# Row numbers for the node gathers copied on chip by the scalar engine, and a per-round pacing semaphore for the layer gathers

A Trainium2 kernel in raw Bass, reviewed for correctness before it was run.

## The reference

~~~python
import numpy as np
import jax
import jax.numpy as jnp
def _softmax(x, axis=-1):
    return jax.nn.softmax(x, axis=axis)
def _gelu(x):
    return jax.nn.gelu(x, approximate=True)
def _silu(x):
    return jax.nn.silu(x)
def _sigmoid(x):
    return jax.nn.sigmoid(x)
def _layernorm(x, axis=-1, eps=1e-05):
    m = jnp.mean(x, axis=axis, keepdims=True)
    v = jnp.var(x, axis=axis, keepdims=True)
    return (x - m) / jnp.sqrt(v + eps)
def _scatter_add(tgt, idx, src, axis=0):
    return tgt.at[idx].add(src)
def _segment_sum(src, seg, n):
    return jax.ops.segment_sum(src, seg, n)
kernel_name = 'mk_gnn_preln_d2_gnn_r8_b230d1'
def setup_inputs(seed: int=0):
    np.random.seed(seed)
    _w = jnp.asarray
    def _rec_inputs():
        import jax
        import jax.numpy as jnp
        _gk = jax.random.key(seed)
        x = 7.22e-05 + 1 * jax.random.normal(jax.random.fold_in(_gk, 1), (6250, 256), jnp.float32)
        src = jax.random.randint(jax.random.fold_in(_gk, 2), (100000,), 0, 6250, jnp.int32)
        dst = jax.random.randint(jax.random.fold_in(_gk, 3), (100000,), 0, 6250, jnp.int32)
        _o = jnp.argsort(dst, stable=True)
        src = src[_o]
        dst = dst[_o]
        edge_type_64 = jax.random.randint(jax.random.fold_in(_gk, 12), (100000,), 0, 64, jnp.int32)
        return (x, src, dst, edge_type_64)
    x, src, dst, edge_type_64 = _rec_inputs()
    def _L0_gnn_setup():
        import jax, jax.numpy as jnp
        import numpy as np
        import math
        N = 4096
        E = N * 16
        D = 256
        H = 8
        DH = 32
        TD = H * DH
        FFN = 1024
        L = 2
        EPS = 1e-05
        def _layernorm(x, g, b):
            mu = jnp.mean(x, axis=-1, keepdims=True)
            var = jnp.mean(jnp.square(x - mu), axis=-1, keepdims=True)
            return (x - mu) * jax.lax.rsqrt(var + EPS) * g + b
        key = jax.random.key(seed)
        ks = jax.random.split(key, 16)
        w = lambda k, *s: jax.random.normal(k, s, dtype=jnp.float32) * 0.02
        return {'x': jax.random.normal(ks[0], (N, D), dtype=jnp.float32), 'edge_index': jax.random.randint(ks[1], (2, E), 0, N, dtype=jnp.int64).astype(jnp.int32), 'w_in': w(ks[2], D, D), 'b_in': jnp.zeros((D,), jnp.float32), 'ln1_g': jnp.ones((L, D), jnp.float32), 'ln1_b': jnp.zeros((L, D), jnp.float32), 'ln2_g': jnp.ones((L, D), jnp.float32), 'ln2_b': jnp.zeros((L, D), jnp.float32), 'wq': w(ks[3], L, D, TD), 'bq': jnp.zeros((L, TD), jnp.float32), 'wk': w(ks[4], L, D, TD), 'bk': jnp.zeros((L, TD), jnp.float32), 'wv': w(ks[5], L, D, TD), 'bv': jnp.zeros((L, TD), jnp.float32), 'wo': w(ks[6], L, TD, D), 'bo': jnp.zeros((L, D), jnp.float32), 'w1': w(ks[7], L, D, FFN), 'b1': jnp.zeros((L, FFN), jnp.float32), 'w2': w(ks[8], L, FFN, D), 'b2': jnp.zeros((L, D), jnp.float32)}
    _L0_gnn_all = _L0_gnn_setup()
    _L0_gnn_in = {k: v for k, v in _L0_gnn_all.items() if k in ('w_in', 'b_in', 'ln1_g', 'ln1_b', 'ln2_g', 'ln2_b', 'wq', 'bq', 'wk', 'bk', 'wv', 'bv', 'wo', 'bo', 'w1', 'b1', 'w2', 'b2')}
    del _L0_gnn_all
    def _L1_gnn_setup():
        import jax, jax.numpy as jnp
        import numpy as np
        N_NODES = 6250
        N_EDGES = 62500
        IN_DIM = 256
        HID = 64
        HEADS = 4
        N_REL = 64
        key = jax.random.key(seed)
        ks = jax.random.split(key, 16)
        s = 0.02
        return {'node_features': jax.random.normal(ks[0], (N_NODES, IN_DIM), jnp.float32), 'edge_index': jax.random.randint(ks[1], (2, N_EDGES), 0, N_NODES, jnp.int32), 'edge_relations': jax.random.randint(ks[2], (N_EDGES,), 0, N_REL, jnp.int32), 'query_emb': jax.random.normal(ks[3], (IN_DIM,), jnp.float32), 'Wq': jax.random.normal(ks[4], (IN_DIM, HID * HEADS), jnp.float32) * s, 'bq': jnp.zeros((HID * HEADS,), jnp.float32), 'Wk': jax.random.normal(ks[5], (IN_DIM, HID * HEADS), jnp.float32) * s, 'bk': jnp.zeros((HID * HEADS,), jnp.float32), 'Wv': jax.random.normal(ks[6], (IN_DIM, HID * HEADS), jnp.float32) * s, 'bv': jnp.zeros((HID * HEADS,), jnp.float32), 'rel_w': jax.random.normal(ks[7], (N_REL, HID), jnp.float32) * s, 'Wo': jax.random.normal(ks[8], (HID * HEADS, IN_DIM), jnp.float32) * s, 'bo': jnp.zeros((IN_DIM,), jnp.float32), 'gamma': jnp.ones((IN_DIM,), jnp.float32), 'beta': jnp.zeros((IN_DIM,), jnp.float32)}
    _L1_gnn_all = _L1_gnn_setup()
    _L1_gnn_in = {k: v for k, v in _L1_gnn_all.items() if k in ('query_emb', 'Wq', 'bq', 'Wk', 'bk', 'Wv', 'bv', 'rel_w', 'Wo', 'bo', 'gamma', 'beta')}
    del _L1_gnn_all
    return {'x': x, 'src': src, 'dst': dst, 'edge_type_64': edge_type_64, 'L0_gnn_w_in': _L0_gnn_in['w_in'], 'L0_gnn_b_in': _L0_gnn_in['b_in'], 'L0_gnn_ln1_g': _L0_gnn_in['ln1_g'], 'L0_gnn_ln1_b': _L0_gnn_in['ln1_b'], 'L0_gnn_ln2_g': _L0_gnn_in['ln2_g'], 'L0_gnn_ln2_b': _L0_gnn_in['ln2_b'], 'L0_gnn_wq': _L0_gnn_in['wq'], 'L0_gnn_bq': _L0_gnn_in['bq'], 'L0_gnn_wk': _L0_gnn_in['wk'], 'L0_gnn_bk': _L0_gnn_in['bk'], 'L0_gnn_wv': _L0_gnn_in['wv'], 'L0_gnn_bv': _L0_gnn_in['bv'], 'L0_gnn_wo': _L0_gnn_in['wo'], 'L0_gnn_bo': _L0_gnn_in['bo'], 'L0_gnn_w1': _L0_gnn_in['w1'], 'L0_gnn_b1': _L0_gnn_in['b1'], 'L0_gnn_w2': _L0_gnn_in['w2'], 'L0_gnn_b2': _L0_gnn_in['b2'], 'L1_gnn_query_emb': _L1_gnn_in['query_emb'], 'L1_gnn_Wq': _L1_gnn_in['Wq'], 'L1_gnn_bq': _L1_gnn_in['bq'], 'L1_gnn_Wk': _L1_gnn_in['Wk'], 'L1_gnn_bk': _L1_gnn_in['bk'], 'L1_gnn_Wv': _L1_gnn_in['Wv'], 'L1_gnn_bv': _L1_gnn_in['bv'], 'L1_gnn_rel_w': _L1_gnn_in['rel_w'], 'L1_gnn_Wo': _L1_gnn_in['Wo'], 'L1_gnn_bo': _L1_gnn_in['bo'], 'L1_gnn_gamma': _L1_gnn_in['gamma'], 'L1_gnn_beta': _L1_gnn_in['beta']}
def reference(x, src, dst, edge_type_64, L0_gnn_w_in, L0_gnn_b_in, L0_gnn_ln1_g, L0_gnn_ln1_b, L0_gnn_ln2_g, L0_gnn_ln2_b, L0_gnn_wq, L0_gnn_bq, L0_gnn_wk, L0_gnn_bk, L0_gnn_wv, L0_gnn_bv, L0_gnn_wo, L0_gnn_bo, L0_gnn_w1, L0_gnn_b1, L0_gnn_w2, L0_gnn_b2, L1_gnn_query_emb, L1_gnn_Wq, L1_gnn_bq, L1_gnn_Wk, L1_gnn_bk, L1_gnn_Wv, L1_gnn_bv, L1_gnn_rel_w, L1_gnn_Wo, L1_gnn_bo, L1_gnn_gamma, L1_gnn_beta):
    import jax
    import jax.numpy as jnp
    def _L0_gnn_ref(x, edge_index, w_in, b_in, ln1_g, ln1_b, ln2_g, ln2_b, wq, bq, wk, bk, wv, bv, wo, bo, w1, b1, w2, b2):
        import jax, jax.numpy as jnp
        import numpy as np
        import math
        N = 4096
        E = N * 16
        D = 256
        H = 8
        DH = 32
        TD = H * DH
        FFN = 1024
        L = 2
        EPS = 1e-05
        def _layernorm(x, g, b):
            mu = jnp.mean(x, axis=-1, keepdims=True)
            var = jnp.mean(jnp.square(x - mu), axis=-1, keepdims=True)
            return (x - mu) * jax.lax.rsqrt(var + EPS) * g + b
        n = x.shape[0]
        src0, dst0 = (edge_index[0], edge_index[1])
        deg = jax.ops.segment_sum(jnp.ones_like(src0, jnp.float32), dst0, num_segments=n)
        ar = jnp.arange(n, dtype=src0.dtype)
        src = jnp.concatenate([src0, ar])
        dst = jnp.concatenate([dst0, ar])
        h = x @ w_in + b_in
        scale = 1.0 / math.sqrt(DH)
        for l in range(L):
            xn = _layernorm(h, ln1_g[l], ln1_b[l])
            q = (xn @ wq[l] + bq[l]).reshape(n, H, DH)
            k = (xn @ wk[l] + bk[l]).reshape(n, H, DH)
            v = (xn @ wv[l] + bv[l]).reshape(n, H, DH)
            scores = jnp.einsum('ehd,ehd->eh', q[dst], k[src]) * scale
            m = jax.ops.segment_max(scores, dst, num_segments=n)
            ex = jnp.exp(scores - m[dst])
            z = jax.ops.segment_sum(ex, dst, num_segments=n)
            attn = ex / z[dst]
            agg = jax.ops.segment_sum(attn[:, :, None] * v[src], dst, num_segments=n)
            agg = jnp.where((deg > 0)[:, None, None], agg, 0.0)
            h = h + agg.reshape(n, TD) @ wo[l] + bo[l] * jnp.where(deg > 0, 1.0, 1.0)[:, None] * 0 + agg.reshape(n, TD) @ wo[l] * 0
            h = h - agg.reshape(n, TD) @ wo[l]
            h = h + (agg.reshape(n, TD) @ wo[l] + bo[l]) - bo[l] * 0
            xn2 = _layernorm(h, ln2_g[l], ln2_b[l])
            ffn = jax.nn.gelu(xn2 @ w1[l] + b1[l], approximate=False) @ w2[l] + b2[l]
            h = h + ffn
        return h
    def _L1_gnn_ref(node_features, edge_index, edge_relations, query_emb, Wq, bq, Wk, bk, Wv, bv, rel_w, Wo, bo, gamma, beta):
        import jax, jax.numpy as jnp
        import numpy as np
        N_NODES = 6250
        N_EDGES = 62500
        IN_DIM = 256
        HID = 64
        HEADS = 4
        N_REL = 64
        N = node_features.shape[0]
        D = rel_w.shape[1]
        H = Wq.shape[1] // D
        enh = node_features + 0.1 * query_emb[None, :]
        Q = (enh @ Wq + bq).reshape(N, H, D)
        K = (enh @ Wk + bk).reshape(N, H, D)
        V = (enh @ Wv + bv).reshape(N, H, D)
        src, dst = (edge_index[0], edge_index[1])
        rel = rel_w[edge_relations]
        mod_k = K[src] + 0.2 * rel[:, None, :]
        scores = jnp.einsum('ehd,ehd->eh', Q[dst], mod_k) / D ** 0.5
        seg_max = jax.ops.segment_max(scores, dst, num_segments=N)
        ex = jnp.exp(scores - seg_max[dst])
        denom = jax.ops.segment_sum(ex, dst, num_segments=N)
        w = ex / denom[dst]
        agg = jax.ops.segment_sum(w[:, :, None] * V[src], dst, num_segments=N)
        deg = jax.ops.segment_sum(jnp.ones((src.shape[0],), jnp.float32), dst, num_segments=N)
        msgs = jnp.where(deg[:, None, None] > 0, agg, V)
        out = msgs.reshape(N, H * D) @ Wo + bo
        x = out + node_features
        mu = jnp.mean(x, axis=-1, keepdims=True)
        var = jnp.var(x, axis=-1, keepdims=True)
        return (x - mu) / jnp.sqrt(var + 1e-05) * gamma + beta
    edge_index = jnp.stack([src, dst])
    h = jnp.maximum(_layernorm(x, axis=-1), 0.0)
    x = x + _L0_gnn_ref(h, edge_index, L0_gnn_w_in, L0_gnn_b_in, L0_gnn_ln1_g, L0_gnn_ln1_b, L0_gnn_ln2_g, L0_gnn_ln2_b, L0_gnn_wq, L0_gnn_bq, L0_gnn_wk, L0_gnn_bk, L0_gnn_wv, L0_gnn_bv, L0_gnn_wo, L0_gnn_bo, L0_gnn_w1, L0_gnn_b1, L0_gnn_w2, L0_gnn_b2)
    h = jnp.maximum(_layernorm(x, axis=-1), 0.0)
    x = x + _L1_gnn_ref(h, edge_index, edge_type_64, L1_gnn_query_emb, L1_gnn_Wq, L1_gnn_bq, L1_gnn_Wk, L1_gnn_bk, L1_gnn_Wv, L1_gnn_bv, L1_gnn_rel_w, L1_gnn_Wo, L1_gnn_bo, L1_gnn_gamma, L1_gnn_beta)
    return x
_drawn_inputs = setup_inputs
def setup_inputs(seed=0):
    import zlib
    import numpy as np
    out = dict(_drawn_inputs(seed))
    spreads = {'L0_gnn_b_in': (0.0, 0.1),
     'L0_gnn_ln1_g': (1.0, 0.6),
     'L0_gnn_ln1_b': (0.0, 0.484),
     'L0_gnn_ln2_g': (1.0, 0.2),
     'L0_gnn_ln2_b': (0.0, 0.424),
     'L0_gnn_bq': (0.0, 0.8),
     'L0_gnn_bk': (0.0, 2.0),
     'L0_gnn_bv': (0.0, 0.1),
     'L0_gnn_bo': (0.0, 0.1),
     'L0_gnn_b1': (0.0, 0.1),
     'L0_gnn_b2': (0.0, 0.1),
     'L1_gnn_bq': (0.0, 2.0),
     'L1_gnn_bk': (0.0, 2.0),
     'L1_gnn_bv': (0.0, 0.295),
     'L1_gnn_bo': (0.0, 0.1),
     'L1_gnn_gamma': (1.0, 0.2),
     'L1_gnn_beta': (0.0, 0.1)}
    factors = {'L0_gnn_wq': 8.0,
     'L0_gnn_wk': 8.0,
     'L1_gnn_query_emb': 7.698,
     'L1_gnn_Wq': 8.0,
     'L1_gnn_Wk': 8.0,
     'L1_gnn_rel_w': 200.0}
    for name, (base, spread) in spreads.items():
        noise = np.random.default_rng([zlib.crc32(name.encode()), seed]).standard_normal(out[name].shape)
        drawn = base * np.exp(spread * noise) if base else spread * noise
        out[name] = jnp.asarray(drawn.astype(out[name].dtype))
    for name, factor in factors.items():
        out[name] = (out[name] * factor).astype(out[name].dtype)
    return out
~~~

## The kernel before

This version passed the check below.

Parts that the change does not touch are left out, as marked.

~~~python
from contextlib import ExitStack, nullcontext
import numpy as np
import concourse.bass as bass
from concourse import mybir
F32 = mybir.dt.float32
I32 = mybir.dt.int32
BF16 = mybir.dt.bfloat16
ALU = mybir.AluOpType
ACT = mybir.ActivationFunctionType
AX_X = mybir.AxisListType.X
P = 128
N = 6250
E = 100000
D = 256
F = 1024
NB = -(-N // P)
NPAD = NB * P
KD = D // P
KF = F // P
HB = 16
EP = -(-E // P // HB) * HB
EPAD = EP * P
CH = 4
CPS = 6
W = CH * CPS
KMAX = NB + E // W
TYPES = 64
GROUPS = W * TYPES // 512
CLASSES = 64
BIG = 3e38
EPS = 1e-5
REC = 5 * D
AT_K, AT_V, AT_Q, AT_H, AT_X = (n * D for n in range(5))
OUT_RING = 3
LANDED = 16 * CH
BESIDE = 2
META_RING = 4
PACKED = 8
WORD = 256
PARTIAL_FROM = 3
NODES_AT = 32
SLOTS_AT = 34
LATER_AT = 41
assert EP == HB * NB and NB == 49
HEADS = [8, 8, 4]
RING = 4
SETTLED = []
DEPTH = 3
SCATTER_LAG = 5
STORE_LAG = 6
LIGHT = 9
# ... lines 52 to 60 left out
class Passed:
    def __init__(self, eng, semaphore, by=1):
        self.eng, self.semaphore, self.by = eng, semaphore, by
        self.count = eng.alloc_register()
        eng.reg_mov(self.count, 0)
    def wait(self):
        self.eng.reg_add(self.count, self.count, self.by)
        self.eng.wait_ge(self.semaphore, self.eng.snap(self.count, min_val=1))
# ... lines 69 to 82 left out
def build(nc, x, src, dst, edge_type_64, w, out):
    with ExitStack() as ctx:
        def sb(name, shape, dt=F32):
            return ctx.enter_context(nc.sbuf_tensor(name, shape, dt))
        def pb(name, shape, dt=F32):
            return ctx.enter_context(nc.psum_tensor(name, shape, dt))
        def sem(name):
            return ctx.enter_context(nc.semaphore(name))
        def dram(name, shape, dt=F32):
            return nc.dram_tensor(name, shape, dt).ap()
# ... lines 93 to 208 left out
        EW = EP + W
# ... lines 210 to 232 left out
        BIASES = B_ALL // D
        bias_rest = carve(D)[0:BIASES]
        bias_part = carve(3 * D, BF16).rearrange("p (n d) -> p n d", n=3)[0:BIASES]
        GR = 7
        GC = CLASSES * NB // GR
# ... lines 238 to 332 left out
        class Blocks:
# ... lines 334 to 339 left out
            def next(self, b):
# ... lines 341 to 351 left out
                return last, before[0], earlier, before[1]
            def slots(self):
                return nc.s_assert_within(self.eng.snap((self.word // PACKED) % (WORD // PACKED)), 0, W,
                                          skip_runtime_bounds_check_because="a round has no more slots")
# ... lines 356 to 367 left out
        def later_number(q):
            return nc.s_assert_within(q, 0, KMAX - NB - 1, skip_runtime_bounds_check_because="all rounds but the blocks' first are at most one per W edges")
        def round_number(k):
            return nc.s_assert_within(k, 0, KMAX - 1, skip_runtime_bounds_check_because="a block has a round per W edges of its fullest node at most")
        def behind(b, lag):
# ... lines 373 to 414 left out
        with nc.Block() as block:
            @block.sync
            def _(sp):
                def load_x(i):
                    rows = N - (NB - 1) * P if isinstance(i, int) and i == NB - 1 else P
                    if not isinstance(i, int) or i >= RING:
                        sp.wait_ge(p_xna, i - RING + 1)
                        settle(sp)
                    if not isinstance(i, int) or i:
                        sp.wait_ge(p_x, 16 * i)
                        settle(sp)
                    at = slice(i * P, i * P + rows) if isinstance(i, int) else bass.ds(i * P, P)
                    sp.dma_start(flat(x_in[0:rows, one(i % RING), :]), x[at, :]).then_inc(p_x, 16)
                def store_record(i):
                    sp.wait_ge(p_rec, i + 1)
# ... lines 430 to 445 left out
                def store_later(j):
                    earlier, before_j = later.next(j)
                    with sp.If(earlier > 0):
                        with sp.Fori(0, earlier) as r:
                            q = later_number(before_j + r)
                            sp.wait_ge(p_slot, q + 1)
                            sp.dma_start(slot_index[bass.ds(q + NB, 1)].rearrange("a p w -> p (a w)"),
                                         flat(idx[:, one(q % 2), :])).then_inc(p_slotst, 16)
                            sp.dma_start(slot_meta[bass.ds(q + NB, 1)].rearrange("a p w -> p (a w)"),
                                         flat(meta[:, one(q % 2), :])).then_inc(p_slotst, 16)
                            sp.wait_ge(p_slotst, 32 * (q + 1))
                            settle(sp)
# ... lines 458 to 466 left out
                for to, of in first_loads:
                    sp.dma_start(to, of, allow_slow_non_contiguous=True).then_inc(t_w_first, 16)
                load_x(1)
                sp.wait_ge(t_split, 1)
# ... lines 471 to 484 left out
                for to, of in small_loads:
                    sp.dma_start(to, of, allow_slow_non_contiguous=True).then_inc(t_rel, 16)
                for to, of in later_loads:
                    sp.dma_start(to, of, allow_slow_non_contiguous=True).then_inc(t_w, 16)
                with sp.Fori(NB // 2 + 1, NODES_AT) as t:
                    iteration(t)
                iteration(NODES_AT)
                sp.wait_ge(t_scat, 16 * NB)
                sp.dma_start(node_rank[:, 0:NB, :], node_table.rearrange("(b p) c -> p b c", p=P)).then_inc(t_nodes, 16)
                iteration(NODES_AT + 1)
                sp.wait_ge(t_bt, 1)
# ... lines 496 to 522 left out
            def _(pool):
                def gather_later(earlier):
                    with pool.If(earlier > 0):
                        with pool.Fori(0, earlier):
                            asked.wait()
                            settle(pool)
                            pool.indirect_dma_start(
                                window_later[:], None, windows, bass.IndirectOffsetOnAxis(ap=window_at_later[:], axis=0),
                                bounds_check=EPAD - 1, oob_is_err=False).then_inc(p_win_later, 16)
                        pool.nop()
                nc.gpsimd.iota(iota_i, pattern=[[1, P]], base=0, channel_multiplier=0).then_inc(t_iota, 1)
                nc.gpsimd.iota(part_i, pattern=[[1, 1]], base=0, channel_multiplier=1).then_inc(t_iota, 1)
                nc.gpsimd.iota(payload[:, :, 0:1], pattern=[[P, NB], [1, 1]], base=0,
                               channel_multiplier=1).then_inc(t_iota, 1)
# ... lines 537 to 557 left out
            def _(dve):
# ... lines 559 to 648 left out
                def relations():
# ... lines 650 to 662 left out
                    nc.vector.memset(rec_in[:, :, AT_X:AT_X + D], 0.0)
                def nodes():
                    dve.wait_ge(t_nodes, 16)
                    settle(dve)
# ... lines 667 to 698 left out
                def later_rounds(j):
                    earlier, before_j = later.next(j)
                    with dve.If(earlier > 0):
# ... lines 702 to 705 left out
                        with dve.Fori(0, earlier) as r:
# ... lines 707 to 709 left out
                            nc.vector.tensor_copy(window_at_later[:], round_at[:, 0:1]).then_inc(p_wat_later, 1)
                            landed.wait()
                            settle(dve)
                            with dve.If(q >= 2):
                                stored.wait()
                                settle(dve)
                            m = flat(meta[:, one(q % 2), :])
# ... lines 717 to 719 left out
                            chain(nc.vector.tensor_scalar(m[:, 0:W], valid[:], 0.5, BIG, ALU.subtract, ALU.mult))
                            nc.vector.tensor_copy(flat(idx[:, one(q % 2), :]), index_f[:]).then_inc(p_slot, 1)
                            dve.wait_ge(p_slot, q + 1)
                            settle(dve)
# ... lines 724 to 727 left out
                def iteration(t):
# ... lines 729 to 738 left out
                    if exists(t - 2):
                        if not isinstance(t, int) or t - 2 >= RING:
                            dve.wait_ge(p_recst, 32 * (t - 1 - RING))
                            settle(dve)
                        dve.wait_ge(p_h, t - 1)
# ... lines 744 to 799 left out
            def _(act):
                def record(i):
                    act.wait_ge(p_qkv, i + 1)
                    nc.scalar.copy(part(i, 0, 2), ps_kv)
                    nc.scalar.copy(part(i, 2, 3), ps_q[:, 0:D]).then_inc(p_rec, 1)
                def windows_of(c, u):
                    if not isinstance(c, int) or c >= 2:
# ... lines 807 to 814 left out
                def iteration(t):
# ... lines 816 to 829 left out
                    if exists(t - 1):
                        act.wait_ge(p_ta, t)
                        nc.scalar.copy(xnaT[:], ps_t).then_inc(p_taT, 1)
                    if exists(t - 4):
                        record(t - 4)
# ... lines 835 to 865 left out
            def _(pe):
# ... lines 867 to 872 left out
                def degree_sums():
                    pe.wait_ge(t_deg, 1)
                    nc.tensor.matmul(ps_big[:, 0, 0:NB], below, deg, start=True, stop=True).then_inc(t_pre, 1)
                    nc.tensor.matmul(ps_big[:, 1, 0:NB], ones_f, deg, start=True, stop=True).then_inc(t_pre, 1)
                def class_groups():
                    pe.wait_ge(t_member, 1)
                    for g in range(GR):
# ... lines 880 to 883 left out
                        pe.matmul(ps_big[:, 1, 0:GC], ones_b, member[:, g * GC:(g + 1) * GC], start=True,
                                  stop=True).then_inc(t_grp, 1)
                def turn_degrees():
                    pe.wait_ge(t_degr, 1)
# ... lines 888 to 922 left out
                with pe.Fori(5, NB // 4) as t:
                    iteration(t, lambda: histogram(t * 4, 0))
                    for q in range(1, 4):
                        histogram(t * 4 + q, q % 2)
                iteration(NB // 4)
                histogram(NB - 1, 0)
                iteration(NB // 4 + 1)
                degree_sums()
                iteration(NB // 4 + 2)
                class_groups()
                with pe.Fori(NB // 4 + 3, NODES_AT) as t:
                    iteration(t)
                iteration(NODES_AT)
                turn_degrees()
                with pe.Fori(NODES_AT + 1, NB) as t:
                    iteration(t)
                for t in range(NB, NB + 4):
                    iteration(t)
        moved_by_dma = ("idx", "meta", *(f"kv{c}" for c in range(CPS)), "rec", "recx", "recst", "scat", "wload", "nodes")
        of_round = ("mul", "score", "relk", "round")
        of_block = (*of_round, "start", "last", "zsum", "norm", "evened", "residual", "stats2", "scale1")
        between = {name: sem(name) for name in (*of_block,
            "to_exp", "exped", "scaled", "weighted", "summed", "acc",
            "second", "scale2", "aggTs", "w", "var1", "sd1", "var2", "sd2", "rs1", "xn1", "xT1", "xTs1", "f1", "g", "f2", "rs2", "xn2", "xT2", "xTs2", "qkv", "recq", "types", "typesT", "typesTs", "pairs", "away", "onehot", "relp", "relrow", "outx",
            "used", "taken", "query", "node", "zinit", "pause")}
        numbers = sorted(handle.num for handle in between.values())
        assert numbers[-1] - numbers[0] == len(numbers) - 1
        for l in range(3):
            H = HEADS[l]
            DH = D // H
            scale = 1.0 / float(np.sqrt(DH))
            typed = l == 2
            by_rec = 16
            kept = AT_K if l == 0 else AT_V
            s = dict(between, **{name: sem(f"l{l}_{name}") for name in moved_by_dma})
            if l:
                with nc.Block() as block:
                    @block.gpsimd
                    def _(pool):
                        pool.sem_clear(range(numbers[0], numbers[-1] + 1))
            kv_sem = [s[f"kv{c}"] for c in range(CPS)]
            scw = sc[:, 0:W * H]
            smw = sm[:, 0:(W + 1) * H]
# ... lines 966 to 997 left out
            with nc.Block() as block:
                @block.sync
                def _(sp):
                    def load_feed_forward():
                        sp.dma_start(w_1, of_rows(w["L0_gnn_w1"][l])).then_inc(s["wload"], 16)
                        sp.dma_start(w_2, of_rows(w["L0_gnn_w2"][l])).then_inc(s["wload"], 16)
                    looked_up, scored = Passed(sp, s["to_exp"]), Passed(sp, s["scaled"])
                    released = Passed(sp, s["outx"])
                    def load_slots(k, row):
                        with sp.If(k >= 2):
                            looked_up.wait()
                            settle(sp)
                        with sp.If(k >= 1):
                            sp.wait_ge(s["idx"], 16 * k)
                            settle(sp)
                        sp.dma_start(flat(idx[:, one(k % 2), :]),
                                     slot_index[one(row)].rearrange("a p w -> p (a w)")).then_inc(s["idx"], 16)
                        with sp.If(k >= META_RING):
                            scored.wait()
                            settle(sp)
                        with sp.If(k >= 1):
                            sp.wait_ge(s["meta"], 16 * k)
                            settle(sp)
                        sp.dma_start(flat(meta[:, one(k % META_RING), :]),
                                     slot_meta[one(row)].rearrange("a p w -> p (a w)")).then_inc(s["meta"], 16)
                    def load_record(b):
                        def load(a, z, of):
                            sp.dma_start(flat(rec_in[:, one(b % RING), a:z]), of).then_inc(s["rec"], 16)
                        with sp.If(b >= RING):
                            released.wait()
                            settle(sp)
                        with sp.If(b >= 1):
                            sp.wait_ge(s["rec"], by_rec * b)
                            settle(sp)
                        row = rec_dram[l][one(b)].rearrange("a p n -> p (a n)")
                        load(AT_K, AT_X, row) if l == 1 else load(AT_V, REC, row)
                    def load_nodes(b):
                        with sp.If(b >= RING):
                            gathered.wait()
                            settle(sp)
                        with sp.If(b >= 1):
                            sp.wait_ge(s["nodes"], 16 * b)
                            settle(sp)
                        sp.dma_start(node_at[:, one(b % RING)], node_rows[one(b)].rearrange("a p c -> p (a c)"),
                                     allow_slow_non_contiguous=True).then_inc(s["nodes"], 16)
                    def store_record(b):
                        recorded.wait()
                        settle(sp)
                        with sp.If(b >= 1) if not isinstance(b, int) else nullcontext():
                            stored.wait()
                            settle(sp)
                        sp.dma_start(rec_dram[l + 1][one(b)].rearrange("a p n -> p (a n)"),
                                     flat(rec_out[:, one(b % OUT_RING), kept:kept + 4 * D])).then_inc(s["recst"], 16)
                    recorded = Passed(sp, s["recq"])
                    stored, gathered = Passed(sp, s["recst"], 16), Passed(sp, s["recx" if l else "rec"], 16)
                    blocks = Blocks(sp)
                    with sp.Fori(0, NB) as b:
                        if not typed:
                            load_nodes(b)
                            with sp.If(b >= STORE_LAG):
                                store_record(behind(b, STORE_LAG))
                                sp.nop()
                        _, _, earlier, rounds_before = blocks.next(b)
                        load_slots(round_number(rounds_before), b)
                        if l:
                            load_record(b)
                        if not typed:
                            with sp.If(b < 1):
                                load_feed_forward()
                                sp.nop()
                        with sp.If(earlier > 0):
                            with sp.Fori(0, earlier) as j:
                                load_slots(round_number(rounds_before + j + 1),
                                           round_number(rounds_before + j - b + NB))
                            sp.nop()
                    if not typed:
                        for b in range(NB - STORE_LAG, NB):
                            store_record(b)
                        stored.wait()
                        settle(sp)
                @block.gpsimd
                def _(pool):
                    summed, recorded = Passed(pool, s["summed"]), Passed(pool, s["recq"])
                    scattered = Passed(pool, s["scat"], 16)
                    paused = Passed(pool, s["pause"])
                    pool.sem_inc(s["pause"], 1)
                    def scatter(b):
                        def do(u):
                            if typed:
                                to, of = out, rec_out[:, u, 0:D]
                            else:
                                to, of = kv_dram[l + 1], rec_out[:, u, AT_K:AT_K + 2 * D]
                            pool.indirect_dma_start(
                                to, bass.IndirectOffsetOnAxis(ap=scatter_to[:, u:u + 1], axis=0), of, None,
                                bounds_check=N - 1, oob_is_err=False).then_inc(s["scat"], 16)
                        recorded.wait()
                        settle(pool)
                        with pool.If(b >= 1) if not isinstance(b, int) else nullcontext():
                            scattered.wait()
                            settle(pool)
                        pick(pool, b % OUT_RING, do, range(OUT_RING))
                    def gather_nodes(b):
                        landed = s["recx" if l else "rec"]
                        def do(u):
                            to, of = (rec_in[:, u, AT_X:REC], x) if l else (rec_in[:, u, AT_K:AT_X], rec_by_node)
                            pool.indirect_dma_start(
                                to, None, of, bass.IndirectOffsetOnAxis(ap=node_at[:, u:u + 1], axis=0),
                                bounds_check=N - 1, oob_is_err=False).then_inc(landed, 16)
                        with pool.If(b >= RING):
                            released.wait()
                            settle(pool)
                        with pool.If(b >= 1):
                            pool.wait_ge(landed, 16 * b)
                            settle(pool)
                        pool.wait_ge(s["nodes"], 16 * (b + 1))
                        settle(pool)
                        pick(pool, b % RING, do, range(RING))
                    def gather_round(u, k, slots_left):
                        def gather(c, slots):
                            for slot in range(c * CH, c * CH + slots):
                                pool.indirect_dma_start(
                                    kv[:, u * W + slot, :], None, kv_dram[l],
                                    bass.IndirectOffsetOnAxis(ap=idx[:, u, slot:slot + 1], axis=0)).then_inc(
                                        kv_sem[c], 16 if slot < c * CH + slots - 1 else 16 * (CH - slots + 1))
                                if not typed:
                                    paused.wait()
                                    settle(pool)
                                    nc.gpsimd.memset(pause[:], 0.0).then_inc(s["pause"], 1)
                        def free(c):
                            pool.wait_ge(s["used"], k * CPS + c + 1)
                            settle(pool)
                            pool.wait_ge(s["taken"], k * CPS + c + 1)
                            settle(pool)
                        def some(c):
                            with pool.If(slots_left > c * CH + 1):
                                with pool.If(slots_left > c * CH + 2):
                                    gather(c, 3)
                                    pool.nop()
                                with pool.Else():
                                    gather(c, 2)
                                    pool.nop()
                                pool.nop()
                            with pool.Else():
                                gather(c, 1)
                                pool.nop()
                        free(0)
                        gather(0, CH)
                        for c in range(1, CPS):
                            with pool.If(slots_left > c * CH):
                                free(c)
                                if c < PARTIAL_FROM:
                                    gather(c, CH)
                                else:
                                    with pool.If(slots_left >= (c + 1) * CH):
                                        gather(c, CH)
                                        pool.nop()
                                    with pool.Else():
                                        some(c)
                                        pool.nop()
                                pool.nop()
                            pool.nop()
                    released = Passed(pool, s["outx" if l else "var1"])
                    blocks = Blocks(pool)
                    with pool.Fori(0, NB) as b:
# ... lines 1162 to 1169 left out
                        with pool.Fori(0, earlier + 1) as j:
                            k = round_number(rounds_before + j)
                            slots_left = pool.snap((earlier - j) * W + slots, min_val=0, max_val=KMAX * W)
                            pool.wait_ge(s["idx"], 16 * (k + 1))
                            settle(pool)
                            pick(pool, k % 2, lambda u: gather_round(u, k, slots_left))
                            pool.nop()
                    for b in range(NB - SCATTER_LAG, NB):
                        scatter(b)
                    scattered.wait()
                    settle(pool)
                @block.vector
                def _(dve):
# ... lines 1183 to 1187 left out
                    def landed(c):
                        landings[c].wait()
                        dve.sem_inc(s["taken"], 1)
                    def scores(k, filled, meanwhile=lambda: None, half=None):
# ... lines 1192 to 1264 left out
                    def maxima(step, k, filled):
                        dve.wait_ge(s["meta"], 16 * (k + 1))
                        settle(dve)
                        dve.wait_ge(s["start"], 1 if typed else 2)
# ... lines 1269 to 1363 left out
                    def row_free(b):
                        if not isinstance(b, int) or b >= OUT_RING:
                            with nullcontext() if isinstance(b, int) else dve.If(b >= OUT_RING):
                                scattered.wait()
                                settle(dve)
                                stored.wait()
                                settle(dve)
                                dve.nop()
                    def second(b):
# ... lines 1373 to 1378 left out
                        else:
                            nc.vector.tensor_tensor(h1[:], h1[:], ps_w[:, D:2 * D], ALU.add).then_inc(s["second"], 1)
                            dve.wait_ge(s["second"], b + 1)
                            settle(dve)
                            dve.wait_ge(s["recx"], 16 * (b + 1))
                            settle(dve)
                            nc.vector.tensor_tensor(flat(to[:, :, AT_X:AT_X + D]), h1[:], x_in,
# ... lines 1386 to 1498 left out
                def _(act):
                    def sum_out(k):
                        act.wait_ge(s["summed"], k + 1)
                        nc.scalar.copy(acc[:], ps_acc[:, 0:D]).then_inc(s["acc"], 1)
                    def free_unused(k, filled):
                        act.wait_ge(s["summed"], k + 1)
# ... lines 1505 to 1513 left out
                    def take_sums(rounds):
                        act.wait_ge(s["summed"], rounds)
                        nc.scalar.copy(aggT[:], ps_accT).then_inc(s["aggTs"], 1)
                    def query_row(b):
                        act.wait_ge(s["rec"], by_rec * (b + 1))
                        settle(act)
                        nc.scalar.copy(ps_query, flat(rec_in[:, one(b % RING), AT_Q:AT_Q + D])).then_inc(s["query"], 1)
                    def exp_round(k, upcoming=None):
                        act.wait_ge(s["to_exp"], k + 1)
# ... lines 1523 to 1526 left out
                    def match_types(k):
                        act.wait_ge(s["meta"], 16 * (k + 1))
                        settle(act)
                        nc.scalar.copy(types[:], flat(meta[:, one(k % META_RING), W:2 * W])).then_inc(s["types"], 1)
                        act.wait_ge(s["typesT"], k + 1)
                        nc.scalar.copy(typesT, ps_types).then_inc(s["typesTs"], 1)
                        def away(g):
                            act.wait_ge(s["pairs"], k * GROUPS + g + 1)
# ... lines 1535 to 1551 left out
                    def start(b, k):
                        act.wait_ge(s["rec"], by_rec * (b + 1))
                        settle(act)
                        if not isinstance(b, int) or b:
# ... lines 1556 to 1599 left out
                    def record(b):
                        to = rec_out[:, one(b % OUT_RING), :]
                        act.wait_ge(s["qkv"], b + 1)
                        nc.scalar.copy(flat(to[:, :, 0:2 * D]), ps_kv)
                        nc.scalar.copy(scatter_to[:, one(b % OUT_RING)], flat(node_rank[:, one(b), 0:1]))
                        nc.scalar.copy(flat(to[:, :, 2 * D:3 * D]), ps_w[:, 0:D]).then_inc(s["recq"], 1)
                    def turn_out(b):
                        act.wait_ge(s["xT1"], b + 1)
                        for c in range(KD):
                            ins = nc.scalar.activation(xnaT[:, c, :], ps_t[:, c, :], ACT.Copy, scale=gamma[:, c:c + 1])
                        ins.then_inc(s["xTs1"], 1)
                    def finish(b):
                        if not isinstance(b, int) or b >= OUT_RING:
                            with nullcontext() if isinstance(b, int) else act.If(b >= OUT_RING):
                                scattered.wait()
                                settle(act)
                                act.nop()
                        nc.scalar.copy(scatter_to[:, one(b % OUT_RING)], flat(node_rank[:, one(b), 0:1]))
                        act.wait_ge(s["outx"], b + 1)
                        nc.scalar.copy(flat(rec_out[:, one(b % OUT_RING), 0:D]), ps_out).then_inc(s["recq"], 1)
                    def load_exp():
                        nc.scalar.activation(warm[:], eps_col[:], ACT.Exp)
                    def typed_iteration(b):
                        if exists(b - 1):
                            take_sums(act.snap(blocks.rounds, min_val=1))
                            free_behind(b)
                        if exists(b):
                            counts = blocks.next(b)
                            k, chunk0, filled = last_round(counts)
                            act.reg_mov(last_filled, filled)
                            def whole(k, chunk0, filled):
                                match_types(next_round(k))
                                take_relations(next_round(k))
                                exp_round(k)
                                sum_out(k)
                            earlier_rounds(act, counts, whole)
                            if not last_block(b):
                                match_types(next_round(k))
                            exp_round(k, None if last_block(b) else b + 1)
                        if exists(b - 1):
                            act.wait_ge(s["var1"], b)
                            deviation(0, s["sd1"])
                            normed1(b - 1)
                        if exists(b) and not last_block(b):
                            take_relations(next_round(k))
                        if exists(b - 1):
# ... lines 1646 to 1652 left out
                    def iteration(b):
# ... lines 1654 to 1667 left out
                        if exists(b - 1) and exists(b - 2) and not typed:
# ... lines 1669 to 1671 left out
                            deviations(s["sd1"])
                        elif exists(b - 1):
                            act.wait_ge(s["var1"], b)
                            deviation(0, s["sd1"])
                        elif exists(b - 2) and not typed:
                            act.wait_ge(s["var2"], b - 1)
                            deviation(1, s["sd2"])
                        if exists(b - 1):
                            normed1(b - 1)
                        elif exists(b - 2) and not typed:
                            act.wait_ge(s["rs2"], 1)
                            settle(act)
                        if exists(b - 2) and not typed:
                            normed2(b - 2)
                        if exists(b - 3) and not typed:
                            record(b - 3)
                        if exists(b - 1) and not typed:
                            feed_forward(b - 1)
                        if exists(b - 2) and not typed:
                            turn_normed(b - 2)
                        if exists(b):
                            free_unused(k, filled)
                    last_filled = act.alloc_register(f"l{l}_last_filled")
                    blocks = Blocks(act)
                    scattered = Passed(act, s["scat"], 16)
                    if typed:
                        match_types(0)
                        take_relations(0)
                    query_row(0)
                    if typed:
                        start(0, 0)
                        load_exp()
                    iterate(act, typed_iteration if typed else iteration, whole=NB - 1)
                @block.tensor
                def _(pe):
                    def sums(k, chunk0, filled):
                        pe.wait_ge(s["scaled"], k + 1)
                        nc.tensor.matmul(ps_acc[:, 0:D], ident[:], acc_scaled[:], start=True, stop=False,
                                         skip_group_check=True)
                        with pe.Fori(0, filled) as c:
                            pe.wait_ge(s["weighted"], chunk0 + c + 1)
                            at = chunks[:, one((k % 2) * CPS + c), :, D:2 * D]
                            for slot in range(CH):
                                mm = nc.tensor.matmul(ps_acc[:, 0:D], ident[:], at[:, :, slot, :].rearrange(
                                    "p a d -> p (a d)"), start=False, stop=False, skip_group_check=True)
                            mm.then_inc(s["used"], 1)
                        nc.tensor.matmul(ps_acc[:, 0:32], ident_b[:], zeros_b[:, 0:32], start=False, stop=True,
                                         skip_group_check=True).then_inc(s["summed"], 1)
                    def turned_sums(k, chunk0, filled):
                        pe.wait_ge(s["scaled"], k + 1)
                        for half in range(KD):
                            nc.tensor.matmul(ps_accT[:, half, :], acc_scaled[:, half * P:(half + 1) * P], ident[:],
                                             is_transpose=True, start=(half == 0), stop=False, skip_group_check=True)
                        def chunk(u, c):
                            pe.wait_ge(s["weighted"], chunk0 + c + 1)
# ... lines 1727 to 1741 left out
                        nc.tensor.matmul(ps_acc[:, 0:32], ident_b[:], zeros_b[:, 0:32], start=False, stop=True,
                                         skip_group_check=True).then_inc(s["summed"], 1)
                    def relation_rows(k):
                        if not isinstance(k, int):
# ... lines 1746 to 1780 left out
                    def out_sums(b):
# ... lines 1782 to 1789 left out
                        nc.tensor.matmul(ps_out, ident[:], flat(rec_in[:, one(b % RING), AT_X:AT_X + D]), start=False,
                                         stop=True).then_inc(s["outx"], 1)
                    def turn_hidden(b):
                        pe.wait_ge(s["xn1"], b + 1)
                        transposes(ps_t, xna, s["xT1"])
                    def feed_forward(b):
                        pe.wait_ge(s["xTs1"], b + 1)
                        if not typed:
                            pe.wait_ge(s["wload"], 32)
                            settle(pe)
                        for f in range(KF):
# ... lines 1801 to 1876 left out
_WEIGHTS = [
# ... lines 1878 to 1882 left out
def kernel(**inputs):
# ... lines 1884 to 1887 left out
    def give(name, a):
        arrays[f"in_{name}"] = a
        aps[name] = nc.dram_tensor(f"in_{name}", a.shape, mybir.dt.from_np(a.dtype), kind="ExternalInput").ap()
# ... lines 1891 to 1900 left out
    out = nc.dram_tensor("out", (N, D), F32, kind="ExternalOutput").ap()
# ... lines 1902 to 1905 left out
~~~

## The change

The row numbers that steer the per-block node gathers in layers 0 and 1 no longer come through a small strided DMA per block. ScalarE copies them from the resident `node_rank` into the four-slot ring `node_at` and signals `node`, and the Pool queue waits on that. The pacing memsets between row gathers now count from zero in every round, with constant wait values after a `sem_clear`, which removes a running register and several instructions per slot. SP also asks for the block's record before its slots.

~~~diff
--- before.py
+++ after.py
@@ -937,9 +937,9 @@
                 with pe.Fori(NODES_AT + 1, NB) as t:
                     iteration(t)
                 for t in range(NB, NB + 4):
                     iteration(t)
-        moved_by_dma = ("idx", "meta", *(f"kv{c}" for c in range(CPS)), "rec", "recx", "recst", "scat", "wload", "nodes")
+        moved_by_dma = ("idx", "meta", *(f"kv{c}" for c in range(CPS)), "rec", "recx", "recst", "scat", "wload")
         of_round = ("mul", "score", "relk", "round")
         of_block = (*of_round, "start", "last", "zsum", "norm", "evened", "residual", "stats2", "scale1")
         between = {name: sem(name) for name in (*of_block,
             "to_exp", "exped", "scaled", "weighted", "summed", "acc",
@@ -1030,17 +1030,8 @@
                             sp.wait_ge(s["rec"], by_rec * b)
                             settle(sp)
                         row = rec_dram[l][one(b)].rearrange("a p n -> p (a n)")
                         load(AT_K, AT_X, row) if l == 1 else load(AT_V, REC, row)
-                    def load_nodes(b):
-                        with sp.If(b >= RING):
-                            gathered.wait()
-                            settle(sp)
-                        with sp.If(b >= 1):
-                            sp.wait_ge(s["nodes"], 16 * b)
-                            settle(sp)
-                        sp.dma_start(node_at[:, one(b % RING)], node_rows[one(b)].rearrange("a p c -> p (a c)"),
-                                     allow_slow_non_contiguous=True).then_inc(s["nodes"], 16)
                     def store_record(b):
                         recorded.wait()
                         settle(sp)
                         with sp.If(b >= 1) if not isinstance(b, int) else nullcontext():
@@ -1048,20 +1039,19 @@
                             settle(sp)
                         sp.dma_start(rec_dram[l + 1][one(b)].rearrange("a p n -> p (a n)"),
                                      flat(rec_out[:, one(b % OUT_RING), kept:kept + 4 * D])).then_inc(s["recst"], 16)
                     recorded = Passed(sp, s["recq"])
-                    stored, gathered = Passed(sp, s["recst"], 16), Passed(sp, s["recx" if l else "rec"], 16)
+                    stored = Passed(sp, s["recst"], 16)
                     blocks = Blocks(sp)
                     with sp.Fori(0, NB) as b:
                         if not typed:
-                            load_nodes(b)
                             with sp.If(b >= STORE_LAG):
                                 store_record(behind(b, STORE_LAG))
                                 sp.nop()
                         _, _, earlier, rounds_before = blocks.next(b)
-                        load_slots(round_number(rounds_before), b)
                         if l:
                             load_record(b)
+                        load_slots(round_number(rounds_before), b)
                         if not typed:
                             with sp.If(b < 1):
                                 load_feed_forward()
                                 sp.nop()
@@ -1076,12 +1066,13 @@
                         stored.wait()
                         settle(sp)
                 @block.gpsimd
                 def _(pool):
+                    if l == 0:
+                        for _ in range(62):
+                            pool.sem_inc(s["pause"], 1)
                     summed, recorded = Passed(pool, s["summed"]), Passed(pool, s["recq"])
                     scattered = Passed(pool, s["scat"], 16)
-                    paused = Passed(pool, s["pause"])
-                    pool.sem_inc(s["pause"], 1)
                     def scatter(b):
                         def do(u):
                             if typed:
                                 to, of = out, rec_out[:, u, 0:D]
@@ -1108,22 +1099,24 @@
                             settle(pool)
                         with pool.If(b >= 1):
                             pool.wait_ge(landed, 16 * b)
                             settle(pool)
-                        pool.wait_ge(s["nodes"], 16 * (b + 1))
+                        pool.wait_ge(s["node"], b + 1)
                         settle(pool)
                         pick(pool, b % RING, do, range(RING))
                     def gather_round(u, k, slots_left):
                         def gather(c, slots):
                             for slot in range(c * CH, c * CH + slots):
+                                if not typed and slot:
+                                    if slot > 1:
+                                        pool.wait_ge(s["pause"], slot - 1)
+                                    nc.gpsimd.memset(pause[:], 0.0).then_inc(s["pause"], 1)
+                                    if slot == c * CH + slots - 1:
+                                        pool.wait_ge(s["pause"], slot)
                                 pool.indirect_dma_start(
                                     kv[:, u * W + slot, :], None, kv_dram[l],
                                     bass.IndirectOffsetOnAxis(ap=idx[:, u, slot:slot + 1], axis=0)).then_inc(
                                         kv_sem[c], 16 if slot < c * CH + slots - 1 else 16 * (CH - slots + 1))
-                                if not typed:
-                                    paused.wait()
-                                    settle(pool)
-                                    nc.gpsimd.memset(pause[:], 0.0).then_inc(s["pause"], 1)
                         def free(c):
                             pool.wait_ge(s["used"], k * CPS + c + 1)
                             settle(pool)
                             pool.wait_ge(s["taken"], k * CPS + c + 1)
@@ -1139,8 +1132,10 @@
                                 pool.nop()
                             with pool.Else():
                                 gather(c, 1)
                                 pool.nop()
+                        if not typed:
+                            pool.sem_clear(range(s["pause"].num, s["pause"].num + 1))
                         free(0)
                         gather(0, CH)
                         for c in range(1, CPS):
                             with pool.If(slots_left > c * CH):
@@ -1618,8 +1613,21 @@
                         act.wait_ge(s["outx"], b + 1)
                         nc.scalar.copy(flat(rec_out[:, one(b % OUT_RING), 0:D]), ps_out).then_inc(s["recq"], 1)
                     def load_exp():
                         nc.scalar.activation(warm[:], eps_col[:], ACT.Exp)
+                    def row_numbers(b):
+                        if not isinstance(b, int) or b >= RING:
+                            act.wait_ge(s["recx" if l else "rec"], 16 * (b - RING + 1))
+                            settle(act)
+                        nc.scalar.copy(node_at[:, one(b % RING)], flat(node_rank[:, one(b), 0:1])).then_inc(s["node"], 1)
+                    def next_row_numbers(b):
+                        if not isinstance(b, int):
+                            with act.If(b < NB - RING):
+                                row_numbers(nc.s_assert_within(
+                                    b + RING, RING, NB - 1, skip_runtime_bounds_check_because="the branch ahead"))
+                                act.nop()
+                        elif b < NB - RING:
+                            row_numbers(b + RING)
                     def typed_iteration(b):
                         if exists(b - 1):
                             take_sums(act.snap(blocks.rounds, min_val=1))
                             free_behind(b)
@@ -1689,15 +1697,19 @@
                             feed_forward(b - 1)
                         if exists(b - 2) and not typed:
                             turn_normed(b - 2)
                         if exists(b):
+                            next_row_numbers(b)
                             free_unused(k, filled)
                     last_filled = act.alloc_register(f"l{l}_last_filled")
                     blocks = Blocks(act)
                     scattered = Passed(act, s["scat"], 16)
                     if typed:
                         match_types(0)
                         take_relations(0)
+                    if not typed:
+                        for b in range(RING):
+                            row_numbers(b)
                     query_row(0)
                     if typed:
                         start(0, 0)
                         load_exp()
~~~

## The check

The check is the build for the chip, then a run in the instruction-level simulator with its race detector on. The run must end, and the outputs must be finite and agree with the reference within bounds. The ways it can end:

A. it passes
B. a data race: two accesses to the same memory (SBUF, PSUM or DRAM) that nothing orders, a PSUM bank conflict among them
C. a semaphore race: a wait that different increments can meet, or an increment or clear that is not ordered with a wait and can change what the wait sees
D. deadlock or hang: instructions wait on each other for ever, whether the build finds the cycle, the simulator stops, or the run times out
E. NaN or inf turns up in an output or on the way
F. wrong values: finite, but they differ from the reference by more than the check allows
G. a read of memory that was never written or still holds another tile's data, or an access out of bounds
H. the build refuses the kernel: no space, an operand or instruction that the hardware rules do not allow, or a check of the builder such as low-precision accumulation
I. the chip stops the program with an error

## The review, before the run

**`pause` semaphore (least trusted).** Only Pool increments, waits on and clears it.
- In a round, slot 0 makes no memset. Slot s ≥ 1 makes exactly one, so s increments have been issued after slot s.
- Slot 2 waits for 1, slot 3 for 2, slot 4 for 3. Each value equals the increments issued so far, so a wait has one meaning and the writes of `pause[:]` are serial.
- The last slot of each `gather` also waits for `slot`. For `gather(0, CH)` this is 3. For `gather(3, 1)`, slot 12 waits 11, makes the 12th memset, then waits 12. For `gather(5, 3)` the last slot is 22 and waits 22.
- A partial chunk is always the round's last, because the next `slots_left > c * CH` is false. No increment is therefore outstanding when the next round reaches `pool.sem_clear(range(s["pause"].num, ...))`. Slot 1 of that round may start its memset without a wait.

The 62 `sem_inc` calls in layer 0 raise the count to 62 with no wait before the first clear. Increments and clear are in the program order of one engine, and nothing waits on `pause` between them. A detector that treats `sem_inc` as completing late could object; this is the main remaining doubt. Layer 1 starts from the clear between layers, and layer 2 never touches `pause`.

**Lost `settle` calls.** The waits on `pause` now stand directly before a memset or an indirect DMA. Other code waits directly before its instruction too, for example `act.wait_ge(s["summed"], k + 1)` and `sp.wait_ge(t_scat, 16 * NB)`.

**`node_at` ring.** ScalarE writes slot b % 4, and Pool's gather b reads it after `pool.wait_ge(s["node"], b + 1)`.
- Reuse is guarded by `act.wait_ge(..., 16 * (b - RING + 1))`, the full completion of gather b − 4.
- `landed` is `rec` in layer 0, where SP loads no record, and `recx` in layer 1. Each gets 16 per gather, and Pool waits for 16·b before gather b, so counts cannot mix.
- Increments of `node` are 4 up front plus one for each b in 0..44, so 49 in all. The last wait is for 49.
- `node` already belongs to `between`, so it is cleared between layers.

**Deadlock on ScalarE.** The first four copies precede `query_row(0)`, so Pool's first gather can proceed before ScalarE waits for `rec`.
- At the end of iteration b ScalarE waits for gather b. That gather needs `node` ≥ b + 1, given at iteration b − 4, and the release of block b − 4.
- Neither depends on the end of iteration b. `free_unused` now follows this wait, but gather b should not need it.

**SP order.** `load_record(b)` now precedes `load_slots`, so slots of block b wait behind `outx` of block b − 4.
- The stages visible on ScalarE reach three blocks back and look one round ahead, so block b − 4 should release without the slots of block b.
- Pool's node gather in layer 1 already waits for the same release.
- The middle of the DVE and Pool loops is not shown, which leaves some risk.

**Values and types.** The copy uses the same source slice as `scatter_to`, `node_rank[:, one(b), 0:1]`. Numbers stay below 6272, exact in ScalarE's fp32. All 128 partitions are written. Rows at or above N are skipped by `bounds_check=N - 1` as before. `node_rank` stays resident for `record`.

**Build.** No visible use of `s["nodes"]` or `gathered` remains. The asserted range 4..48 keeps wait values at 16 or more and indices legal. A few more ScalarE registers are needed inside the branch.

Chances: A 0.70, B 0.04, C 0.11, D 0.07, E 0.01, F 0.02, G 0.01, H 0.03, I 0.01.

Forecast: A

## The result

The version passed the check. It also gave the right result on a Trainium2 chip.

## Why

The version passed the simulator run with its race detector on, and it gave the right result on a Trainium2 chip. No variant with a part left out was run, so every slip below is marked not run.

**The clear of `pause` each round.** Pool alone increments, waits on and clears this semaphore. A clear is safe only if no memset's increment can still arrive. The closing wait gives that: `if slot == c * CH + slots - 1:` followed by `pool.wait_ge(s["pause"], slot)`.
- In `gather(0, CH)` the three memsets belong to slots 1, 2 and 3, and the closing wait asks for 3.
- If the round then stops in `gather(3, 1)`, slot 12 waits for 11, makes the twelfth memset and waits for 12.

Because the test uses `slots` and not `CH`, a partial chunk closes its count as well. Had it read `c * CH + CH - 1`, a partial chunk would end with one memset open, and its increment could land after the next `pool.sem_clear(...)` (not run).

The waits inside a round ask for `slot - 1`, which is exactly the number of increments issued so far. Each wait therefore has one meaning, and two memsets never write `pause[:]` at once.

**The 62 increments in layer 0.** They lift the count before any round, and the first round's clear removes them. No wait on `pause` comes between. The pass shows that the detector accepts increments and a clear of one engine in program order here. The printed lines do not show what the increments are for.

**The ring `node_at`.** ScalarE writes and signals `node`; Pool reads after `pool.wait_ge(s["node"], b + 1)`. The count is 4 copies up front and one for each b from 0 to 44, so 49 for 49 gathers.

Slot b % 4 is written again only after `16 * (b - RING + 1)` on the gather's semaphore, which is the full count of gather b − 4. Pool also waits for `16 * b` before gather b, so two gathers never mix their increments on that semaphore. Without that, part of a later gather's count could stand in for an earlier one (not run); the Trainium skill's "DMA: Bandwidth & Descriptors" describes this for DMAs that share a semaphore.

**The start of ScalarE.** The four `row_numbers(b)` calls stand before `query_row(0)`. In layer 0 `query_row(0)` waits for `rec`, which only the gather raises there. In the other order ScalarE would wait at `query_row(0)` for gather 0, and Pool would wait in gather 0 for `node`, which ScalarE gives only later in its code: a deadlock (not run).

**SP's new order.** In trip b of layers 1 and 2, SP waits in `load_record(b)` for the release of block b − 4 before it loads block b's slots. In layer 2, ScalarE's trip b − 1 asks for those slots at `match_types(next_round(k))`, after `take_sums` for block b − 2 but ahead of `normed1(b - 1)`, which there works on block b − 2. Block b − 4 is handled in ScalarE's trip b − 3, which in the printed lines needs no slots beyond the first of block b − 2, and SP loaded those two trips earlier. So on ScalarE's side in layer 2 the release does not depend on what SP is holding back; for layer 1 and for the other engines the lines are not all printed, and the evidence is that the run ended.

**Not settled by the lines.** That `node_rows` and `node_rank[:, one(b), 0:1]` hold the same numbers for the real nodes follows from the correct outputs, not from printed code. The same holds for where Pool calls `gather_nodes` and for PE's loop order.

## On a chip

The simulator pass leaves open the real timing of the gathers and pacing memsets; the chip run gave the right result, but nothing shown measures that timing. The Trainium skill's "GPSIMD Engine Reference" adds that consecutive Pool instructions are no barrier between its cores; the code waits on each pacing memset's increment before the next one and before the clear.

## The review in hindsight

The forecast was right. The step that decided it was the count on `pause`, with the remark that a partial chunk is always the round's last and that "No increment is therefore outstanding when the next round reaches" the clear. That closed the one place where a new clear met asynchronous increments. The count of `node`, 4 plus 45 against 49, and the placing of the copies ahead of `query_row(0)` closed the ring and the start.

One real weakness is the paragraph on SP's order. It says that block b − 4 "should release without the slots of block b", gives a general reason from ScalarE's stages, and leaves the rest as risk. The printed `typed_iteration` allowed a firmer answer for ScalarE in layer 2: trip b − 3 handles block b − 4 and looks ahead only to block b − 2. The doubt about the 62 `sem_inc` calls was fair to raise, and the pass settled it.

## What to carry to other kernels

When a running wait count is replaced by a clear and constant values, check that on every path to the clear, partial chunks included, a wait or an explicit drain first covers the last increment made by a compute instruction such as a memset. When an on-chip copy replaces a load, count its signals against all waits and check that the first copies stand ahead of any wait that depends on them. When two loads in one queue change places, find the release that the first one waits for and check that it needs nothing now held behind it.
